# A change to a kernel

A Trainium2 kernel in Tile for eight cores. Each change is traced through the code before it is run; then its result is given, and at the end why.

## The inputs

From the reference program:

~~~python
kernel_name = 'mk_conv_preact_d1_conv_nchw512_d28a3c'
_drawn_inputs = setup_float32
def setup_float32(seed: int = 0):
    np.random.seed(seed)
    _w = jnp.asarray
    def _rec_inputs():
        import jax
        import jax.numpy as jnp
        _gk = jax.random.key(0)
        x = -0.0002928 + 1 * jax.random.normal(jax.random.fold_in(_gk, 1), (4, 512, 64, 32), jnp.float32)
        return x
    x = _rec_inputs()
    def _L0_conv_setup():
        import jax, jax.numpy as jnp
        import numpy as np
        HEADS = 8
        EPS = 1e-05
        def _layernorm(x, gamma, beta):
            mu = jnp.mean(x, axis=-1, keepdims=True)
            var = jnp.var(x, axis=-1, keepdims=True)
            return (x - mu) * jax.lax.rsqrt(var + EPS) * gamma + beta
        key = jax.random.key(0)
        ks = jax.random.split(key, 4)
        dim = 512
        x = jax.random.normal(ks[0], (4, dim, 64, 32), dtype=jnp.float32)
        w_qkv = jax.random.normal(ks[1], (dim, 3 * dim), dtype=jnp.float32) * dim ** (-0.5)
        b_qkv = jnp.zeros((3 * dim,), jnp.float32)
        w_out = jax.random.normal(ks[2], (dim, dim), dtype=jnp.float32) * dim ** (-0.5)
        b_out = jnp.zeros((dim,), jnp.float32)
        gamma1 = jnp.ones((dim,), jnp.float32)
        beta1 = jnp.zeros((dim,), jnp.float32)
        gamma2 = jnp.ones((dim,), jnp.float32)
        beta2 = jnp.zeros((dim,), jnp.float32)
        return {'x': x, 'w_qkv': w_qkv, 'b_qkv': b_qkv, 'w_out': w_out, 'b_out': b_out, 'gamma1': gamma1, 'beta1': beta1, 'gamma2': gamma2, 'beta2': beta2}
    _L0_conv_all = _L0_conv_setup()
    _L0_conv_in = {k: v for k, v in _L0_conv_all.items() if k in ('w_qkv', 'b_qkv', 'w_out', 'b_out', 'gamma1', 'beta1', 'gamma2', 'beta2', )}
    del _L0_conv_all
    return {
        "x": x,
        "L0_conv_w_qkv": _L0_conv_in["w_qkv"],
        "L0_conv_b_qkv": _L0_conv_in["b_qkv"],
        "L0_conv_w_out": _L0_conv_in["w_out"],
        "L0_conv_b_out": _L0_conv_in["b_out"],
        "L0_conv_gamma1": _L0_conv_in["gamma1"],
        "L0_conv_beta1": _L0_conv_in["beta1"],
        "L0_conv_gamma2": _L0_conv_in["gamma2"],
        "L0_conv_beta2": _L0_conv_in["beta2"],
    }
def setup_float32(seed=0):
    import zlib
    import numpy as np
    out = dict(_drawn_inputs(seed))
    spreads = {'L0_conv_b_qkv': (0.0, 0.1),
     'L0_conv_b_out': (0.0, 0.1),
     'L0_conv_gamma1': (1.0, 0.2),
     'L0_conv_beta1': (0.0, 0.1),
     'L0_conv_gamma2': (1.0, 0.2),
     'L0_conv_beta2': (0.0, 0.1)}
    factors = {}
    for name, (base, spread) in spreads.items():
        noise = np.random.default_rng([zlib.crc32(name.encode()), seed]).standard_normal(out[name].shape)
        drawn = base * np.exp(spread * noise) if base else spread * noise
        out[name] = jnp.asarray(drawn.astype(out[name].dtype))
    for name, factor in factors.items():
        out[name] = (out[name] * factor).astype(out[name].dtype)
    return out
def setup_inputs():
    return {k: jnp.asarray(v).astype(jnp.bfloat16) for k, v in setup_float32(0).items()}
~~~

## The kernel

This version passes the check below.

~~~python
from concourse import bass, mybir
from concourse.masks import make_identity
from concourse.replica_groups import get_cc_xor_peer_info
F32 = mybir.dt.float32
BF16 = mybir.dt.bfloat16
ACT = mybir.ActivationFunctionType
OP = mybir.AluOpType
ENG = mybir.EngineType
C = 512
CT = 4
TOK = 1024
DH = 64
NP = 4
KT = 8
NL = 4
LW = TOK // NL
CHUNKS = [(0, 256), (256, 256), (512, 256), (768, 128), (896, 128)]
NC_ = len(CHUNKS)
GROUPS = [list(range(8))]
SCALE = DH ** -0.5
def input_shard_spec():
    return {"x": (("core_a", "core_b"), None, "hbm", None)}
def kernel(tc, ins, outs):
    nc = tc.nc
    out = outs[0]
    x_d = ins["x"][0].rearrange("c f t -> c (f t)")
    out_d = out.rearrange("b (t p) f w -> b p t (f w)", p=128)
    with (
        tc.tile_pool(name="const", bufs=1) as cp,
        tc.tile_pool(name="work", bufs=2) as wp,
        tc.tile_pool(name="pt", bufs=12) as ptp,
        tc.tile_pool(name="sc", bufs=3, space=bass.MemoryType.PSUM) as scp,
        tc.tile_pool(name="acc", bufs=1, space=bass.MemoryType.PSUM) as accp,
        tc.tile_pool(name="tmp", bufs=1, space=bass.MemoryType.PSUM) as tmpp,
    ):
        x_sb = cp.tile([128, CT, TOK], BF16, name="x_sb")
        xh = cp.tile([128, CT, TOK], BF16, name="xh")
        res = x_sb
        wraw = cp.tile([128, CT, 3 * C], BF16, name="wraw")
        wg = cp.tile([128, CT, 3 * C], BF16, name="wg")
        woraw = cp.tile([128, CT, C], BF16, name="woraw")
        spare = wraw[:].rearrange("p t f -> p (t f)")
        wo = spare[:, 0:CT * C].rearrange("p (t f) -> p t f", t=CT)
        vecs = cp.tile([28, 128], BF16, name="vecs")
        vt = cp.tile([128, 28], F32, name="vt")
        vtb = cp.tile([128, 28], BF16, name="vtb")
        bvb = cp.tile([128, C], BF16, name="bvb")
        vbias = cp.tile([128, C], BF16, name="vbias")
        qb = cp.tile([128, NP], F32, name="qb")
        cvec = cp.tile([128, CT], F32, name="cvec")
        ident = cp.tile([128, 128], BF16, name="ident")
        ones = cp.tile([128, 512], BF16, name="ones")
        onec = cp.tile([128, 128], BF16, name="onec")
        gmat = cp.tile([128, 128], F32, name="gmat")
        eps = cp.tile([128, 1], F32, name="eps")
        stat = cp.tile([128, CT, 2], F32, name="stat")
        stat_r = cp.tile([128, CT, 2], F32, name="stat_r")
        ks = [[cp.tile([128, TOK], BF16, name=f"k{s}_{p}") for p in range(NP)] for s in "or"]
        vs = [[cp.tile([128, KT, 2, DH + 1], BF16, name=f"v{s}_{p}") for p in range(NP)] for s in "or"]
        qs = [cp.tile([128, TOK], BF16, name=f"q_{p}") for p in range(NP)]
        o_sb = [spare[:, 2048 + 4 * q0:2048 + 4 * (q0 + w)].rearrange("p (i f) -> p i f", f=C) for q0, w in CHUNKS]
        fin = [cp.tile([128, CT, w], BF16, name=f"fin{i}") for i, (_, w) in enumerate(CHUNKS)]
        allf = [cp.tile([128, 7, CT, w], BF16, name=f"allf{i}") for i, (_, w) in enumerate(CHUNKS)]
        shared = [stat_r[:]] + [t[:] for t in ks[1]] + [t[:] for t in vs[1]] + [t[:] for t in allf]
        nc.scalar.preload_act_table_set("natural_log_exp_and_others")
        with tc.collective(replica_groups=GROUPS, sems=2 + 2 * NP + NC_, shared_outs=shared) as cc:
            s_stat, s_k0b, *rest = cc.sems
            s_k, s_v, s_o = rest[:NP], rest[NP:2 * NP], rest[2 * NP:]
            def to_sibling(dst, src, sem):
                n = 0
                for arm in tc.SwitchCoreId([ENG.Pool], n=128):
                    peer = get_cc_xor_peer_info(arm.logical, 1)
                    n = peer.peer_dma_mask.bit_count()
                    cc.remote_dma(dst, src, remote_sem=sem, pid=peer.peer_pid,
                                  routing_id=peer.peer_routing_id, dma_engine_mask=peer.peer_dma_mask)
                cc.wait_inc(sem, n, acquire=[dst])
            def to_rank0(ci):
                q0, w = CHUNKS[ci]
                for arm in tc.SwitchCoreId([ENG.Pool, ENG.SP], n=128):
                    r = arm.logical % 8
                    base = arm.logical - r
                    if r:
                        peer = get_cc_xor_peer_info(arm.logical, r)
                        cc.remote_dma(allf[ci][:, r - 1], fin[ci][:], remote_sem=s_o[ci], pid=peer.peer_pid,
                                      routing_id=peer.peer_routing_id, dma_engine_mask=peer.peer_dma_mask)
                    else:
                        n = sum(get_cc_xor_peer_info(base + i, i).peer_dma_mask.bit_count() for i in range(1, 8))
                        nc.sync.dma_start(out=out_d[0, :, :, q0:q0 + w], in_=fin[ci][:])
                        cc.wait_inc(s_o[ci], n, acquire=[allf[ci][:]])
                        for i in range(1, 8):
                            off = TOK * (i % 2) + q0
                            nc.sync.dma_start(out=out_d[i // 2, :, :, off:off + w], in_=allf[ci][:, i - 1])
            for eng, t in ((nc.sync, 0), (nc.scalar, 3), (nc.sync, 1), (nc.scalar, 2)):
                eng.dma_start(out=x_sb[:, t, :], in_=x_d[128 * t:128 * (t + 1), :])
            wq_d = ins["L0_conv_w_qkv"].rearrange("(t p) f -> p t f", p=128)
            for i, n in ((0, "gamma1"), (1, "beta1")):
                nc.scalar.dma_start(out=vecs[4 * i:4 * i + 4, :], in_=ins["L0_conv_" + n].rearrange("(t p) -> t p", p=128))
            nc.scalar.dma_start(out=vecs[20:24, :], in_=ins["L0_conv_b_qkv"][0:C].rearrange("(t p) -> t p", p=128))
            for j in (1, 0, 2):
                nc.sync.dma_start(out=wraw[:, :, C * j:C * (j + 1)], in_=wq_d[:, :, C * j:C * (j + 1)])
            for i, n in ((2, "gamma2"), (3, "beta2"), (4, "b_out")):
                nc.sync.dma_start(out=vecs[4 * i:4 * i + 4, :], in_=ins["L0_conv_" + n].rearrange("(t p) -> t p", p=128))
            nc.sync.dma_start(out=bvb[:], in_=ins["L0_conv_b_qkv"][2 * C:3 * C].unsqueeze(0).partition_broadcast(128))
            nc.sync.dma_start(out=woraw[:], in_=ins["L0_conv_w_out"].rearrange("(t p) f -> p t f", p=128))
            nc.vector.memset(ones[:], 1.0)
            nc.vector.memset(onec[:], 1.0 / C)
            nc.vector.memset(eps[:], 1e-5)
            make_identity(nc, ident[:])
            nc.gpsimd.memset(gmat[:], 1.0 / 32.0)
            nc.gpsimd.affine_select(out=gmat[:], in_=gmat[:], compare_op=OP.is_ge, fill=0.0, base=0,
                                    pattern=[[-16, 8], [0, 16]], channel_multiplier=1)
            nc.gpsimd.affine_select(out=gmat[:], in_=gmat[:], compare_op=OP.is_ge, fill=0.0, base=15,
                                    pattern=[[16, 8], [0, 16]], channel_multiplier=-1)
            for p in range(NP):
                nc.gpsimd.memset(vs[0][p][:, :, :, DH:DH + 1], 1.0)
            gam1, bet1, gam2, bet2, bo, bq = (vt[:, 4 * i:4 * i + 4] for i in range(6))
            bet1b, bet2b = vtb[:, 4:8], vtb[:, 12:16]
            def tmp_ps(shape=(128, 512), dt=F32):
                return tmpp.tile(list(shape), dt, name="tmp")
            def scale_w(j, p0, p1, eng):
                for t in range(CT):
                    cs = slice(C * j + 128 * p0, C * j + 128 * p1)
                    if eng is nc.scalar:
                        nc.scalar.activation(wg[:, t, cs], wraw[:, t, cs], ACT.Copy, scale=gam1[:, t:t + 1])
                    else:
                        eng.tensor_scalar(wg[:, t, cs], wraw[:, t, cs], gam1[:, t:t + 1], None, OP.mult)
            def warm(n):
                ps = tmp_ps()
                for _ in range(n):
                    nc.tensor.matmul(ps[:], ones[:, 0:128], ones[:], start=True, stop=True)
            with tc.manual_schedule(engines={ENG.PE, ENG.Activation}):
                for t in range(3):
                    bs = wp.tile([128, 2, 6], F32, name="bs", bufs=3)
                    for j in range(2):
                        nc.vector.bn_stats(bs[:, j, :], x_sb[:, t, 512 * j:512 * (j + 1)])
                    nc.vector.bn_aggr(stat[:, t, :], bs[:])
                junk = xh[:, 0, :]
                nc.scalar.activation(junk, x_sb[:, 3, :], ACT.Copy, scale=1.0 / TOK, accum_out=stat[:, 3, 0:1])
                nc.scalar.activation(junk, x_sb[:, 3, :], ACT.Square, scale=1.0 / 32.0, accum_out=stat[:, 3, 1:2])
                msq = wp.tile([128, 3], F32, name="msq", bufs=1)
                nc.vector.tensor_tensor(msq[:], stat[:, 0:3, 0], stat[:, 0:3, 0], OP.mult)
                nc.vector.tensor_tensor(stat[:, 0:3, 1], stat[:, 0:3, 1], msq[:], OP.add)
                to_sibling(stat_r[:], stat[:], s_stat)
                def put_vecs(a, b):
                    pv = tmp_ps((128, 28), BF16)
                    nc.tensor.transpose(pv[:, 0:b], vecs[0:b, :], ident[0:b, 0:b])
                    nc.vector.tensor_copy(vtb[:, a:b], pv[:, a:b])
                    nc.vector.tensor_copy(vt[:, a:b], vtb[:, a:b])
                pv8 = tmp_ps((128, 28), BF16)
                nc.tensor.transpose(pv8[:, 0:8], vecs[0:8, :], ident[0:8, 0:8])
                nc.vector.tensor_copy(vtb[:, 0:8], pv8[:, 0:8])
                nc.vector.tensor_copy(vt[:, 0:8], vtb[:, 0:8])
                warm(8)
                scale_w(1, 0, 1, nc.scalar)
                scale_w(0, 0, 1, nc.scalar)
                warm(8)
                ssum = wp.tile([128, CT, 2], F32, name="ssum", bufs=1)
                nc.vector.tensor_tensor(ssum[:], stat[:], stat_r[:], OP.add)
                gp = tmp_ps((128, CT, 2))
                nc.tensor.matmul(gp[:].rearrange("p a b -> p (a b)"), gmat[:], ssum[:].rearrange("p a b -> p (a b)"), start=True, stop=True)
                gs = wp.tile([128, CT, 2], F32, name="gs", bufs=1)
                nc.vector.tensor_copy(gs[:], gp[:])
                gv = wp.tile([128, CT], F32, name="gv", bufs=1)
                nc.vector.tensor_tensor(gv[:], gs[:, :, 0], gs[:, :, 0], OP.mult)
                nc.vector.tensor_tensor(gv[:], gs[:, :, 1], gv[:], OP.subtract)
                ga = cp.tile([128, CT], F32, name="ga")
                gd = cp.tile([128, CT], F32, name="gd")
                nc.scalar.activation(ga[:], gv[:], ACT.Ln, bias=eps[:])
                nc.scalar.activation(ga[:], ga[:], ACT.Exp, scale=-0.5)
                nc.vector.scalar_tensor_tensor(gd[:], gs[:, :, 0], -1.0, ga[:], OP.mult, OP.mult)
                warm(6)
                ln = {}
                def ln_sums(j):
                    cs = slice(LW * j, LW * (j + 1))
                    gt = wp.tile([128, CT, LW], BF16, name="gt")
                    g2 = wp.tile([128, CT, LW], BF16, name="g2")
                    for t in range(CT):
                        nc.vector.tensor_scalar(gt[:, t, :], x_sb[:, t, cs], ga[:, t:t + 1], gd[:, t:t + 1], OP.mult, OP.add)
                        nc.scalar.activation(g2[:, t, :], x_sb[:, t, cs], ACT.Square, scale=ga[:, t:t + 1], bias=gd[:, t:t + 1])
                    st = tmp_ps((128, 2, LW))
                    for t in range(CT):
                        nc.tensor.matmul(st[:, 0, :], onec[:], gt[:, t, :], start=t == 0, stop=t == CT - 1)
                    for t in range(CT):
                        nc.tensor.matmul(st[:, 1, :], onec[:], g2[:, t, :], start=t == 0, stop=t == CT - 1)
                    mu = wp.tile([128, LW], BF16, name="mu")
                    m2 = wp.tile([128, LW], F32, name="m2")
                    rr = wp.tile([128, LW], BF16, name="rr")
                    nc.scalar.activation(m2[:], st[:, 0, :], ACT.Square)
                    nc.vector.tensor_copy(mu[:], st[:, 0, :])
                    nc.vector.tensor_tensor(m2[:], st[:, 1, :], m2[:], OP.subtract)
                    nc.scalar.activation(m2[:], m2[:], ACT.Ln, bias=eps[:])
                    nc.scalar.activation(rr[:], m2[:], ACT.Exp, scale=-0.5)
                    xc = wp.tile([128, CT, LW], BF16, name="xc")
                    for t in range(CT):
                        nc.vector.tensor_tensor(xc[:, t, :], gt[:, t, :], mu[:], OP.subtract)
                    ln[j] = (xc, rr)
                def kq0(j):
                    xc, rr = ln[j]
                    cs = slice(LW * j, LW * (j + 1))
                    ps = scp.tile([128, 1024], F32, name="sc")
                    for i, off in ((0, C), (1, 0)):
                        for t in range(CT):
                            nc.tensor.matmul(ps[:, 512 * i:512 * i + LW], wg[:, t, off:off + 128], xc[:, t, :], start=t == 0, stop=t == CT - 1)
                    nc.vector.tensor_tensor(ks[0][0][:, cs], ps[:, 0:LW], rr[:], OP.mult)
                    nc.vector.tensor_tensor(qs[0][:, cs], ps[:, 512:512 + LW], rr[:], OP.mult)
                    nc.vector.tensor_scalar(qs[0][:, cs], qs[0][:, cs], qb[:, 0:1], None, OP.add)
                    for t in range(CT):
                        nc.vector.tensor_tensor(xh[:, t, cs], xc[:, t, :], rr[:], OP.mult)
                    if j % 2 == 1:
                        h = slice(512 * (j // 2), 512 * (j // 2) + 512)
                        to_sibling(ks[1][0][:, h], ks[0][0][:, h], s_k[0] if j == 1 else s_k0b)
                def k_piece(p, j):
                    cs = slice(LW * j, LW * (j + 1))
                    ps = tmp_ps((128, LW))
                    for t in range(CT):
                        nc.tensor.matmul(ps[:], wg[:, t, C + 128 * p:C + 128 * (p + 1)], xh[:, t, cs], start=t == 0, stop=t == CT - 1)
                    nc.vector.tensor_copy(ks[0][p][:, cs], ps[:])
                    if j == NL - 1:
                        to_sibling(ks[1][p][:], ks[0][p][:], s_k[p])
                def q_piece(p, j):
                    cs = slice(LW * j, LW * (j + 1))
                    ps = tmp_ps((128, LW))
                    for t in range(CT):
                        nc.tensor.matmul(ps[:], wg[:, t, 128 * p:128 * (p + 1)], xh[:, t, cs], start=t == 0, stop=t == CT - 1)
                    nc.vector.tensor_scalar(qs[p][:, cs], ps[:], qb[:, p:p + 1], None, OP.add)
                def v_piece(p, j):
                    ps = tmp_ps((128, 2, 2, DH))
                    for i in range(2):
                        tt = 2 * j + i
                        for t in range(CT):
                            nc.tensor.matmul(ps[:, i].rearrange("p h d -> p (h d)"), xh[:, t, 128 * tt:128 * (tt + 1)],
                                             wg[:, t, 2 * C + 128 * p:2 * C + 128 * (p + 1)], start=t == 0, stop=t == CT - 1)
                    for i in range(2):
                        nc.vector.tensor_tensor(vs[0][p][:, 2 * j + i, :, 0:DH], ps[:, i],
                                                vbias[:, 128 * p:128 * (p + 1)].rearrange("p (h d) -> p h d", h=2), OP.add)
                    if j == NL - 1:
                        to_sibling(vs[1][p][:], vs[0][p][:], s_v[p])
                def nunits(c):
                    return 16 * CHUNKS[c][1] // 512
                accs = {}
                pts = {}
                def tiles_of(c, u):
                    n = 512 // CHUNKS[c][1]
                    s, k0 = divmod(n * u, KT)
                    return s, range(k0, k0 + n)
                def qk(n):
                    c, p, u = n
                    q0, w = CHUNKS[c]
                    s, kts = tiles_of(c, u)
                    ps = scp.tile([128, 1024], F32, name="sc")
                    for i, kt in enumerate(kts):
                        for hh in range(2):
                            rows = slice(64 * hh, 64 * hh + 64)
                            nc.tensor.matmul(ps[:, 512 * hh + w * i:512 * hh + w * (i + 1)], ks[s][p][rows, 128 * kt:128 * (kt + 1)],
                                             qs[p][rows, q0:q0 + w], start=True, stop=True)
                    pt = ptp.tile([128, 2, 512], BF16, name="pt")
                    nc.scalar.activation(pt[:].rearrange("p h k -> p (h k)"), ps[:], ACT.Exp, scale=SCALE)
                    pts[n] = pt
                def pv_(n):
                    c, p, u = n
                    q0, w = CHUNKS[c]
                    nq = w // 128
                    s, kts = tiles_of(c, u)
                    last = nunits(c) - 1
                    if u == 0:
                        accs[c, p] = accp.tile([128, nq, 2, DH + 1], F32, name="acc")
                    acc, pt = accs[c, p], pts.pop(n)
                    for i, kt in enumerate(kts):
                        for hh in range(2):
                            for qt in range(nq):
                                nc.tensor.matmul(acc[:, qt, hh, :], pt[:, hh, w * i + 128 * qt:w * i + 128 * (qt + 1)],
                                                 vs[s][p][:, kt, hh, :], start=u == 0 and i == 0 and hh == 0 and qt == 0,
                                                 stop=u == last and i == len(kts) - 1, skip_group_check=True)
                    if u == last:
                        rz = wp.tile([128, nq, 2, 1], F32, name="rz")
                        nc.vector.reciprocal(rz[:], acc[:, :, :, DH:DH + 1])
                        nc.vector.tensor_tensor(
                            o_sb[c][:, :, 128 * p:128 * (p + 1)].rearrange("p q (h d) -> p q h d", h=2),
                            acc[:, :, :, 0:DH], rz[:].to_broadcast([128, nq, 2, DH]), OP.mult)
                def finish_chunk(c):
                    q0, w = CHUNKS[c]
                    nq = w // 128
                    osb = o_sb[c]
                    on = wp.tile([128, nq, C], BF16, name="on")
                    onT = wp.tile([128, CT, w], BF16, name="onT")
                    mv = wp.tile([128, nq, 2], F32, name="mv")
                    rs = wp.tile([128, nq], F32, name="rs")
                    def stats():
                        for i in range(nq):
                            bs = wp.tile([128, 6], F32, name="bs2", bufs=4)
                            nc.vector.bn_stats(bs[:], osb[:, i, :])
                            nc.vector.bn_aggr(mv[:, i, :], bs[:])
                    def norm():
                        nc.scalar.activation(rs[:], mv[:, :, 1], ACT.Ln, bias=eps[:])
                        nc.scalar.activation(rs[:], rs[:], ACT.Exp, scale=-0.5)
                        for i in range(nq):
                            nc.vector.tensor_scalar(on[:, i, :], osb[:, i, :], mv[:, i, 0:1], rs[:, i:i + 1], OP.subtract, OP.mult)
                    def tr():
                        tp = tmp_ps((128, CT, w), BF16)
                        for i in range(nq):
                            for t in range(CT):
                                nc.tensor.transpose(tp[:, t, 128 * i:128 * (i + 1)], on[:, i, 128 * t:128 * (t + 1)], ident[:])
                        nc.vector.tensor_copy(onT[:], tp[:])
                    def proj(ct0, n):
                        ps = tmp_ps((128, n, w))
                        for i in range(n):
                            for t in range(CT):
                                nc.tensor.matmul(ps[:, i, :], wo[:, t, 128 * (ct0 + i):128 * (ct0 + i + 1)], onT[:, t, :], start=t == 0, stop=t == CT - 1)
                        nc.vector.tensor_tensor(fin[c][:, ct0:ct0 + n, :], ps[:], res[:, ct0:ct0 + n, q0:q0 + w], OP.add)
                        if ct0 + n == CT:
                            to_rank0(c)
                    n = 1 if w == 256 else 2
                    return [stats, norm, tr] + [lambda ct=ct: proj(ct, n) for ct in range(0, CT, n)]
                def prep_wo():
                    for t in range(CT):
                        nc.vector.tensor_scalar(wo[:, t, :], woraw[:, t, :], gam2[:, t:t + 1], None, OP.mult)
                    ps = tmp_ps((128, CT))
                    for m in range(CT):
                        for t in range(CT):
                            nc.tensor.matmul(ps[:, m:m + 1], woraw[:, t, 128 * m:128 * (m + 1)], bet2b[:, t:t + 1], start=t == 0, stop=t == CT - 1)
                    nc.vector.tensor_tensor(cvec[:], ps[:], bo, OP.add)
                    nc.vector.tensor_tensor(cvec[:], cvec[:], bet1, OP.add)
                def prep_res(t):
                    xg = wp.tile([128, TOK], BF16, name="xg")
                    nc.vector.tensor_scalar(xg[:], xh[:, t, :], gam1[:, t:t + 1], cvec[:, t:t + 1], OP.mult, OP.add)
                    nc.vector.tensor_tensor(res[:, t, :], xg[:], x_sb[:, t, :], OP.add)
                def prep_vecs():
                    put_vecs(8, 24)
                def prep_bias():
                    ps = tmp_ps((128, NP))
                    for m in range(NP):
                        for t in range(CT):
                            nc.tensor.matmul(ps[:, m:m + 1], wraw[:, t, 128 * m:128 * (m + 1)], bet1b[:, t:t + 1], start=t == 0, stop=t == CT - 1)
                    nc.vector.tensor_tensor(qb[:], ps[:], bq, OP.add)
                def prep_vbias():
                    ps = tmp_ps()
                    for t in range(CT):
                        nc.tensor.matmul(ps[:], bet1b[:, t:t + 1].to_broadcast([128, 128]), wraw[:, t, 2 * C:3 * C], start=t == 0, stop=t == CT - 1)
                    nc.vector.tensor_tensor(vbias[:], ps[:], bvb[:], OP.add)
                prep_vecs()
                prep_bias()
                ln_sums(0)
                kq0(0)
                ln_sums(1)
                qk((0, 0, 0))
                scale_w(2, 0, 1, nc.scalar)
                kq0(1)
                prep_vbias()
                qk((0, 0, 1))
                ln_sums(2)
                qk((1, 0, 0))
                qk((1, 0, 1))
                kq0(2)
                v_piece(0, 0)
                v_piece(0, 1)
                qk((0, 0, 2))
                ln_sums(3)
                qk((1, 0, 2))
                qk((2, 0, 0))
                kq0(3)
                v_piece(0, 2)
                v_piece(0, 3)
                qk((2, 0, 1))
                qk((2, 0, 2))
                head = [(0, 0, 0), (0, 0, 1), (1, 0, 0), (1, 0, 1), (0, 0, 2), (1, 0, 2), (2, 0, 0), (2, 0, 1), (2, 0, 2)]
                order = [(0, 0, 3), (1, 0, 3), (2, 0, 3)] + [(c, 0, u) for c in range(NC_) for u in range(nunits(c))
                                                            if not (c < 3 and u < 4)]
                order += [(c, p, u) for p in range(1, NP) for c in range(NC_) for u in range(nunits(c))]
                pv_order = [(c, p, u) for p in range(NP) for c in range(NC_) for u in range(nunits(c))]
                nb = (len(order) + 1) // 2
                done = set(head)
                fill = {}
                def put(j, f):
                    while j in fill:
                        j += 1
                    fill[j] = f
                    return j
                put(0, lambda: [scale_w(j, 1, NP, nc.vector) for j in (1, 2, 0)])
                for p in range(1, NP):
                    b = 11 + 16 * (p - 1)
                    seq = [lambda i=i, p=p: k_piece(p, i) for i in range(NL)]
                    seq += [lambda i=i, p=p: v_piece(p, i) for i in range(NL)]
                    seq += [lambda p=p: q_piece(p, 0)]
                    start, step = (1, 1) if p == 1 else (b - 13, 13 / 9)
                    for i, f in enumerate(seq):
                        put(int(start + step * i), f)
                    for i in range(1, NL):
                        put(b + 4 * i - 3, lambda i=i, p=p: q_piece(p, i))
                extra = [prep_wo] + [lambda t=t: prep_res(t) for t in range(CT)]
                for i, f in enumerate(extra):
                    put(22 + i, f)
                k = 0
                for j in range(nb + 40):
                    if k == len(pv_order) and j >= nb and not fill:
                        break
                    avail = set(done)
                    for n in order[2 * j:2 * j + 2]:
                        qk(n)
                        done.add(n)
                    f = fill.pop(j, None)
                    if f:
                        f()
                    lag = len(done) - k
                    m = 3 if (lag > 5 and not f) else 2
                    for _ in range(m):
                        if k < len(pv_order) and pv_order[k] in (avail if j < nb else done):
                            c, p, u = pv_order[k]
                            pv_(pv_order[k])
                            k += 1
                            if p == NP - 1 and u == nunits(c) - 1:
                                jj = j
                                for g in finish_chunk(c):
                                    jj = put(jj + 1, g)
~~~

## The check

Each version is built for the chip and then run in the instruction-level simulator with its race detector on. The run must end, and the outputs must be finite and agree with the reference within bounds. A version can fail by a data race, a semaphore race, a deadlock, NaN or inf, wrong values, a read of memory that it has not written, or a refusal by the build. The simulator fills memory that was never written with NaN and refuses most reads of bytes that still belong to an earlier tile. Tile gives a tile its slot at its first write; tiles of one tag take their slots in the order in which the code first writes them, while other ready work may be reordered; a deadlock over slots is found when the kernel is built. The race detector takes semaphore waits and drains, with what follows from them, as order. Queue order serves between TensorE's matmuls and transposes, except in the row-tile case below; on another engine it does not order a compute instruction's write after an earlier compute instruction's read, whatever the distance. It also counts as data races, when nothing orders them, two engines on one PSUM bank and 32-partition quadrant, reads included; two matmuls from different row tiles of one tiling mode into one bank and quadrant; and two Pool instructions in which different Q7 cores both read or both write the same 16 partitions, the cores being counted from each operand's start partition. A wait on an engine's compute instruction covers its earlier compute instructions. Most reads of SBUF or PSUM bytes last written under another tensor's name are refused, padding included.

## Change 1, to the kernel above

~~~diff
--- before.py
+++ after.py
@@ -1,5 +1,5 @@
+import numpy as np
 from concourse import bass, mybir
-from concourse.masks import make_identity
 from concourse.replica_groups import get_cc_xor_peer_info
 F32 = mybir.dt.float32
 BF16 = mybir.dt.bfloat16
@@ -49,6 +49,7 @@
         qb = cp.tile([128, NP], F32, name="qb")
         cvec = cp.tile([128, CT], F32, name="cvec")
         ident = cp.tile([128, 128], BF16, name="ident")
+        identf = cp.tile([128, 128], F32, name="identf")
         ones = cp.tile([128, 512], BF16, name="ones")
         onec = cp.tile([128, 128], BF16, name="onec")
         gmat = cp.tile([128, 128], F32, name="gmat")
@@ -63,9 +64,9 @@
         allf = [cp.tile([128, 7, CT, w], BF16, name=f"allf{i}") for i, (_, w) in enumerate(CHUNKS)]
         shared = [stat_r[:]] + [t[:] for t in ks[1]] + [t[:] for t in vs[1]] + [t[:] for t in allf]
         nc.scalar.preload_act_table_set("natural_log_exp_and_others")
-        with tc.collective(replica_groups=GROUPS, sems=2 + 2 * NP + NC_, shared_outs=shared) as cc:
+        with tc.collective(replica_groups=GROUPS, sems=2 + 2 * NP + 2 * NC_, shared_outs=shared) as cc:
             s_stat, s_k0b, *rest = cc.sems
-            s_k, s_v, s_o = rest[:NP], rest[NP:2 * NP], rest[2 * NP:]
+            s_k, s_v, s_n, s_f = rest[:NP], rest[NP:2 * NP], rest[2 * NP:2 * NP + NC_], rest[2 * NP + NC_:]
             def to_sibling(dst, src, sem):
                 n = 0
                 for arm in tc.SwitchCoreId([ENG.Pool], n=128):
@@ -81,38 +82,37 @@
                     base = arm.logical - r
                     if r:
                         peer = get_cc_xor_peer_info(arm.logical, r)
-                        cc.remote_dma(allf[ci][:, r - 1], fin[ci][:], remote_sem=s_o[ci], pid=peer.peer_pid,
+                        cc.remote_dma(allf[ci][:, r - 1], fin[ci][:], remote_sem=(s_n if r < 4 else s_f)[ci], pid=peer.peer_pid,
                                       routing_id=peer.peer_routing_id, dma_engine_mask=peer.peer_dma_mask)
                     else:
-                        n = sum(get_cc_xor_peer_info(base + i, i).peer_dma_mask.bit_count() for i in range(1, 8))
                         nc.sync.dma_start(out=out_d[0, :, :, q0:q0 + w], in_=fin[ci][:])
-                        cc.wait_inc(s_o[ci], n, acquire=[allf[ci][:]])
-                        for i in range(1, 8):
-                            off = TOK * (i % 2) + q0
-                            nc.sync.dma_start(out=out_d[i // 2, :, :, off:off + w], in_=allf[ci][:, i - 1])
-            for eng, t in ((nc.sync, 0), (nc.scalar, 3), (nc.sync, 1), (nc.scalar, 2)):
+                        for sem, rs in ((s_n[ci], range(1, 4)), (s_f[ci], range(4, 8))):
+                            n = sum(get_cc_xor_peer_info(base + i, i).peer_dma_mask.bit_count() for i in rs)
+                            cc.wait_inc(sem, n, acquire=[allf[ci][:, rs[0] - 1:rs[-1]]])
+                            for i in rs:
+                                off = TOK * (i % 2) + q0
+                                nc.sync.dma_start(out=out_d[i // 2, :, :, off:off + w], in_=allf[ci][:, i - 1])
+            for eng, t in ((nc.sync, 0), (nc.scalar, 1), (nc.sync, 3), (nc.scalar, 2)):
                 eng.dma_start(out=x_sb[:, t, :], in_=x_d[128 * t:128 * (t + 1), :])
             wq_d = ins["L0_conv_w_qkv"].rearrange("(t p) f -> p t f", p=128)
             for i, n in ((0, "gamma1"), (1, "beta1")):
                 nc.scalar.dma_start(out=vecs[4 * i:4 * i + 4, :], in_=ins["L0_conv_" + n].rearrange("(t p) -> t p", p=128))
-            nc.scalar.dma_start(out=vecs[20:24, :], in_=ins["L0_conv_b_qkv"][0:C].rearrange("(t p) -> t p", p=128))
             for j in (1, 0, 2):
                 nc.sync.dma_start(out=wraw[:, :, C * j:C * (j + 1)], in_=wq_d[:, :, C * j:C * (j + 1)])
-            for i, n in ((2, "gamma2"), (3, "beta2"), (4, "b_out")):
-                nc.sync.dma_start(out=vecs[4 * i:4 * i + 4, :], in_=ins["L0_conv_" + n].rearrange("(t p) -> t p", p=128))
             nc.sync.dma_start(out=bvb[:], in_=ins["L0_conv_b_qkv"][2 * C:3 * C].unsqueeze(0).partition_broadcast(128))
             nc.sync.dma_start(out=woraw[:], in_=ins["L0_conv_w_out"].rearrange("(t p) f -> p t f", p=128))
+            grp = np.arange(128) // 16
+            nc.gpsimd.dma_start(out=identf[:], in_=nc.inline_tensor(np.eye(128, dtype=np.float32), name="ident_c")[:])
+            nc.gpsimd.dma_start(out=gmat[:], in_=nc.inline_tensor(((grp[:, None] == grp[None, :]) / 32.0).astype(np.float32), name="gmat_c")[:])
+            nc.gpsimd.dma_start(out=vecs[20:24, :], in_=ins["L0_conv_b_qkv"][0:C].rearrange("(t p) -> t p", p=128))
+            for i, n in ((2, "gamma2"), (3, "beta2"), (4, "b_out")):
+                nc.gpsimd.dma_start(out=vecs[4 * i:4 * i + 4, :], in_=ins["L0_conv_" + n].rearrange("(t p) -> t p", p=128))
             nc.vector.memset(ones[:], 1.0)
             nc.vector.memset(onec[:], 1.0 / C)
             nc.vector.memset(eps[:], 1e-5)
-            make_identity(nc, ident[:])
-            nc.gpsimd.memset(gmat[:], 1.0 / 32.0)
-            nc.gpsimd.affine_select(out=gmat[:], in_=gmat[:], compare_op=OP.is_ge, fill=0.0, base=0,
-                                    pattern=[[-16, 8], [0, 16]], channel_multiplier=1)
-            nc.gpsimd.affine_select(out=gmat[:], in_=gmat[:], compare_op=OP.is_ge, fill=0.0, base=15,
-                                    pattern=[[16, 8], [0, 16]], channel_multiplier=-1)
             for p in range(NP):
-                nc.gpsimd.memset(vs[0][p][:, :, :, DH:DH + 1], 1.0)
+                nc.vector.memset(vs[0][p][:, :, :, DH:DH + 1], 1.0)
+            nc.vector.tensor_copy(ident[:], identf[:])
             gam1, bet1, gam2, bet2, bo, bq = (vt[:, 4 * i:4 * i + 4] for i in range(6))
             bet1b, bet2b = vtb[:, 4:8], vtb[:, 12:16]
             def tmp_ps(shape=(128, 512), dt=F32):
@@ -146,69 +146,71 @@
                     nc.tensor.transpose(pv[:, 0:b], vecs[0:b, :], ident[0:b, 0:b])
                     nc.vector.tensor_copy(vtb[:, a:b], pv[:, a:b])
                     nc.vector.tensor_copy(vt[:, a:b], vtb[:, a:b])
-                pv8 = tmp_ps((128, 28), BF16)
-                nc.tensor.transpose(pv8[:, 0:8], vecs[0:8, :], ident[0:8, 0:8])
-                nc.vector.tensor_copy(vtb[:, 0:8], pv8[:, 0:8])
-                nc.vector.tensor_copy(vt[:, 0:8], vtb[:, 0:8])
-                warm(8)
-                scale_w(1, 0, 1, nc.scalar)
-                scale_w(0, 0, 1, nc.scalar)
-                warm(8)
+                put_vecs(0, 8)
+                scale_w(1, 0, 1, nc.vector)
+                scale_w(0, 0, 1, nc.vector)
+                ps = tmp_ps()
+                for _ in range(6):
+                    nc.tensor.matmul(ps[:], ones[:, 0:128], x_sb[:, 2, 0:512], start=True, stop=True)
                 ssum = wp.tile([128, CT, 2], F32, name="ssum", bufs=1)
                 nc.vector.tensor_tensor(ssum[:], stat[:], stat_r[:], OP.add)
                 gp = tmp_ps((128, CT, 2))
                 nc.tensor.matmul(gp[:].rearrange("p a b -> p (a b)"), gmat[:], ssum[:].rearrange("p a b -> p (a b)"), start=True, stop=True)
-                gs = wp.tile([128, CT, 2], F32, name="gs", bufs=1)
-                nc.vector.tensor_copy(gs[:], gp[:])
                 gv = wp.tile([128, CT], F32, name="gv", bufs=1)
-                nc.vector.tensor_tensor(gv[:], gs[:, :, 0], gs[:, :, 0], OP.mult)
-                nc.vector.tensor_tensor(gv[:], gs[:, :, 1], gv[:], OP.subtract)
                 ga = cp.tile([128, CT], F32, name="ga")
                 gd = cp.tile([128, CT], F32, name="gd")
+                nc.scalar.activation(gv[:], gp[:, :, 0], ACT.Square)
+                nc.vector.tensor_tensor(gv[:], gp[:, :, 1], gv[:], OP.subtract)
                 nc.scalar.activation(ga[:], gv[:], ACT.Ln, bias=eps[:])
                 nc.scalar.activation(ga[:], ga[:], ACT.Exp, scale=-0.5)
-                nc.vector.scalar_tensor_tensor(gd[:], gs[:, :, 0], -1.0, ga[:], OP.mult, OP.mult)
-                warm(6)
+                nc.vector.scalar_tensor_tensor(gd[:], gp[:, :, 0], -1.0, ga[:], OP.mult, OP.mult)
                 ln = {}
-                def ln_sums(j):
+                def ln_g(j):
                     cs = slice(LW * j, LW * (j + 1))
                     gt = wp.tile([128, CT, LW], BF16, name="gt")
                     g2 = wp.tile([128, CT, LW], BF16, name="g2")
-                    for t in range(CT):
+                    for t in range(2):
+                        nc.scalar.activation(g2[:, t, :], x_sb[:, t, cs], ACT.Square, scale=ga[:, t:t + 1], bias=gd[:, t:t + 1])
+                    for t in (2, 3, 0, 1):
                         nc.vector.tensor_scalar(gt[:, t, :], x_sb[:, t, cs], ga[:, t:t + 1], gd[:, t:t + 1], OP.mult, OP.add)
-                        nc.scalar.activation(g2[:, t, :], x_sb[:, t, cs], ACT.Square, scale=ga[:, t:t + 1], bias=gd[:, t:t + 1])
+                    nc.vector.tensor_tensor(g2[:, 2:4, :], gt[:, 2:4, :], gt[:, 2:4, :], OP.mult)
+                    ln[j] = [gt, g2]
+                def ln_sum(j):
+                    gt, g2 = ln[j]
                     st = tmp_ps((128, 2, LW))
-                    for t in range(CT):
-                        nc.tensor.matmul(st[:, 0, :], onec[:], gt[:, t, :], start=t == 0, stop=t == CT - 1)
-                    for t in range(CT):
-                        nc.tensor.matmul(st[:, 1, :], onec[:], g2[:, t, :], start=t == 0, stop=t == CT - 1)
+                    for t in (2, 3, 0, 1):
+                        nc.tensor.matmul(st[:, 0, :], onec[:], gt[:, t, :], start=t == 2, stop=t == 1)
+                    for t in (0, 1, 2, 3):
+                        nc.tensor.matmul(st[:, 1, :], onec[:], g2[:, t, :], start=t == 0, stop=t == 3)
                     mu = wp.tile([128, LW], BF16, name="mu")
                     m2 = wp.tile([128, LW], F32, name="m2")
+                    nc.scalar.activation(m2[:], st[:, 0, :], ACT.Square)
+                    nc.scalar.activation(mu[:], st[:, 0, :], ACT.Copy)
+                    nc.vector.tensor_tensor(st[:, 1, :], st[:, 1, :], m2[:], OP.subtract)
+                    xc = wp.tile([128, CT, LW], BF16, name="xc")
+                    nc.vector.tensor_tensor(xc[:], gt[:], mu[:].unsqueeze(1).to_broadcast([128, CT, LW]), OP.subtract)
+                    ln[j] = [st, xc]
+                def ln_rstd(j):
+                    st, xc = ln[j]
                     rr = wp.tile([128, LW], BF16, name="rr")
-                    nc.scalar.activation(m2[:], st[:, 0, :], ACT.Square)
-                    nc.vector.tensor_copy(mu[:], st[:, 0, :])
-                    nc.vector.tensor_tensor(m2[:], st[:, 1, :], m2[:], OP.subtract)
-                    nc.scalar.activation(m2[:], m2[:], ACT.Ln, bias=eps[:])
-                    nc.scalar.activation(rr[:], m2[:], ACT.Exp, scale=-0.5)
-                    xc = wp.tile([128, CT, LW], BF16, name="xc")
-                    for t in range(CT):
-                        nc.vector.tensor_tensor(xc[:, t, :], gt[:, t, :], mu[:], OP.subtract)
-                    ln[j] = (xc, rr)
+                    nc.scalar.activation(st[:, 1, :], st[:, 1, :], ACT.Ln, bias=eps[:])
+                    nc.scalar.activation(rr[:], st[:, 1, :], ACT.Exp, scale=-0.5)
+                    ln[j] = [xc, rr]
                 def kq0(j):
-                    xc, rr = ln[j]
+                    xc, rr = ln.pop(j)
                     cs = slice(LW * j, LW * (j + 1))
                     ps = scp.tile([128, 1024], F32, name="sc")
                     for i, off in ((0, C), (1, 0)):
                         for t in range(CT):
                             nc.tensor.matmul(ps[:, 512 * i:512 * i + LW], wg[:, t, off:off + 128], xc[:, t, :], start=t == 0, stop=t == CT - 1)
+                    nc.vector.tensor_tensor(qs[0][:, cs], ps[:, 512:512 + LW], rr[:], OP.mult)
                     nc.vector.tensor_tensor(ks[0][0][:, cs], ps[:, 0:LW], rr[:], OP.mult)
-                    nc.vector.tensor_tensor(qs[0][:, cs], ps[:, 512:512 + LW], rr[:], OP.mult)
                     nc.vector.tensor_scalar(qs[0][:, cs], qs[0][:, cs], qb[:, 0:1], None, OP.add)
-                    for t in range(CT):
-                        nc.vector.tensor_tensor(xh[:, t, cs], xc[:, t, :], rr[:], OP.mult)
                     if j % 2 == 1:
                         h = slice(512 * (j // 2), 512 * (j // 2) + 512)
                         to_sibling(ks[1][0][:, h], ks[0][0][:, h], s_k[0] if j == 1 else s_k0b)
+                    for t in range(CT):
+                        nc.gpsimd.tensor_tensor(xh[:, t, cs], xc[:, t, :], rr[:], OP.mult)
                 def k_piece(p, j):
                     cs = slice(LW * j, LW * (j + 1))
                     ps = tmp_ps((128, LW))
@@ -337,58 +339,71 @@
                     for t in range(CT):
                         nc.tensor.matmul(ps[:], bet1b[:, t:t + 1].to_broadcast([128, 128]), wraw[:, t, 2 * C:3 * C], start=t == 0, stop=t == CT - 1)
                     nc.vector.tensor_tensor(vbias[:], ps[:], bvb[:], OP.add)
-                prep_vecs()
+                put_vecs(8, 24)
                 prep_bias()
-                ln_sums(0)
+                ln_g(0)
+                warm(5)
+                ln_sum(0)
+                ln_g(1)
+                ln_rstd(0)
                 kq0(0)
-                ln_sums(1)
+                ln_sum(1)
                 qk((0, 0, 0))
-                scale_w(2, 0, 1, nc.scalar)
+                ln_g(2)
+                ln_rstd(1)
                 kq0(1)
+                ln_sum(2)
+                qk((0, 0, 1))
+                ln_g(3)
+                ln_rstd(2)
+                qk((1, 0, 0))
+                kq0(2)
+                scale_w(2, 0, 1, nc.vector)
                 prep_vbias()
-                qk((0, 0, 1))
-                ln_sums(2)
-                qk((1, 0, 0))
                 qk((1, 0, 1))
-                kq0(2)
+                ln_sum(3)
+                qk((0, 0, 2))
+                ln_rstd(3)
+                qk((1, 0, 2))
+                kq0(3)
                 v_piece(0, 0)
                 v_piece(0, 1)
-                qk((0, 0, 2))
-                ln_sums(3)
-                qk((1, 0, 2))
                 qk((2, 0, 0))
-                kq0(3)
+                qk((2, 0, 1))
                 v_piece(0, 2)
                 v_piece(0, 3)
-                qk((2, 0, 1))
-                qk((2, 0, 2))
-                head = [(0, 0, 0), (0, 0, 1), (1, 0, 0), (1, 0, 1), (0, 0, 2), (1, 0, 2), (2, 0, 0), (2, 0, 1), (2, 0, 2)]
-                order = [(0, 0, 3), (1, 0, 3), (2, 0, 3)] + [(c, 0, u) for c in range(NC_) for u in range(nunits(c))
-                                                            if not (c < 3 and u < 4)]
-                order += [(c, p, u) for p in range(1, NP) for c in range(NC_) for u in range(nunits(c))]
-                pv_order = [(c, p, u) for p in range(NP) for c in range(NC_) for u in range(nunits(c))]
-                nb = (len(order) + 1) // 2
+                head = [(0, 0, 0), (0, 0, 1), (1, 0, 0), (1, 0, 1), (0, 0, 2), (1, 0, 2), (2, 0, 0), (2, 0, 1)]
+                order = [(0, 0, 3), (1, 0, 3), (2, 0, 2), (2, 0, 3)] + [(c, 0, u) for c in range(3) for u in range(4, 8)]
+                order += [(c, p, u) for p in range(1, NP) for c in range(3) for u in range(8)]
+                order += [(c, p, u) for c in (3, 4) for p in range(NP) for u in range(4)]
+                pv_order = [(c, p, u) for p in range(NP) for c in range(3) for u in range(8)]
+                pv_order += [(c, p, u) for c in (3, 4) for p in range(NP) for u in range(4)]
+                nb = len(order) // 2
                 done = set(head)
                 fill = {}
-                def put(j, f):
-                    while j in fill:
+                load = {}
+                def put(j, f, cost=1):
+                    while load.get(j, 0) + cost > 1:
                         j += 1
-                    fill[j] = f
+                    load[j] = load.get(j, 0) + cost
+                    fill.setdefault(j, []).append(f)
                     return j
-                put(0, lambda: [scale_w(j, 1, NP, nc.vector) for j in (1, 2, 0)])
+                put(0, lambda: [scale_w(j, 1, NP, nc.vector) for j in (1, 2, 0)], 0)
                 for p in range(1, NP):
-                    b = 11 + 16 * (p - 1)
+                    b = 8 + 12 * (p - 1)
                     seq = [lambda i=i, p=p: k_piece(p, i) for i in range(NL)]
                     seq += [lambda i=i, p=p: v_piece(p, i) for i in range(NL)]
-                    seq += [lambda p=p: q_piece(p, 0)]
-                    start, step = (1, 1) if p == 1 else (b - 13, 13 / 9)
+                    seq.insert(5, lambda p=p: q_piece(p, 0))
+                    start, step = (0, 0.8) if p == 1 else (b - 10, 10 / 9)
                     for i, f in enumerate(seq):
                         put(int(start + step * i), f)
-                    for i in range(1, NL):
+                    for i in range(1, 3):
                         put(b + 4 * i - 3, lambda i=i, p=p: q_piece(p, i))
-                extra = [prep_wo] + [lambda t=t: prep_res(t) for t in range(CT)]
-                for i, f in enumerate(extra):
-                    put(22 + i, f)
+                put(26, prep_wo, 0)
+                for t in range(CT):
+                    put(27 + t, lambda t=t: prep_res(t), 0)
+                for p in range(NP):
+                    put(32 + p, lambda p=p: q_piece(p, 3))
                 k = 0
                 for j in range(nb + 40):
                     if k == len(pv_order) and j >= nb and not fill:
@@ -397,17 +412,24 @@
                     for n in order[2 * j:2 * j + 2]:
                         qk(n)
                         done.add(n)
-                    f = fill.pop(j, None)
-                    if f:
+                    fs = fill.pop(j, [])
+                    for f in fs:
                         f()
                     lag = len(done) - k
-                    m = 3 if (lag > 5 and not f) else 2
+                    m = 3 if (lag > 5 and load.get(j, 0) == 0) else 2
                     for _ in range(m):
                         if k < len(pv_order) and pv_order[k] in (avail if j < nb else done):
                             c, p, u = pv_order[k]
                             pv_(pv_order[k])
                             k += 1
                             if p == NP - 1 and u == nunits(c) - 1:
-                                jj = j
-                                for g in finish_chunk(c):
-                                    jj = put(jj + 1, g)
+                                if c < NC_ - 1:
+                                    st_, nm, tr, *pj = finish_chunk(c)
+                                    put(j + 1, st_, 0)
+                                    put(j + 2, nm, 0)
+                                    jj = put(j + 3, tr, 0.9)
+                                    for g in pj:
+                                        jj = put(jj + 1, g)
+                                else:
+                                    for g in finish_chunk(c):
+                                        g()
~~~

### Trace

1. Hunks in order.
- Imports: `numpy` in, `make_identity` out. New tile `identf` (F32, 512 B per partition).
- Collective semaphores go from 2+8+5 = 15 to 2+8+10 = 20; `s_o` splits into `s_n`, `s_f`.
- `to_rank0`: two waits and two batches of output DMAs.
- `x_sb`, `vecs`, `gmat` and identity loads move; the ones columns of `vs[0]` move to the vector engine.
- Prologue: `scale_w` on vector, six matmuls on `x_sb`, `gs` removed, `gp` read directly.
- `ln_sums` becomes `ln_g`, `ln_sum`, `ln_rstd`; `st` (tag `tmp`, one buffer) lives longer. `kq0` forms `xh` on Pool.
- Head order, `order`, `pv_order`, `put`, fill steps and `finish_chunk` placement change.

2. Space. Const: up to `woraw` 45056; small tiles up to `stat_r`, `identf` included, reach 50272; `ks` 66656; `vs` 83296; `qs` 91488; `fin` 99680; `allf` 157024; `ga`, `gd` 157088. Work: `gt`, `g2`, `xc` 12288; `mu`, `m2`, `rr` 4096; `on`, `onT`, `xg` 12288; small ones 608; together 29280. `pt` 24576. The total is 210944 B. The Trainium skill's SBUF page leaves about 208 KiB, so about 1,900 B remain. PSUM stays at 6 + 1 + 1 banks.

3. Constants. `identf` and `gmat` come by DMA from `nc.inline_tensor`, whose body is not printed. `grp[:, None] == grp[None, :]` over 32 gives 1/32 inside each 16-partition group, as the two `affine_select` calls did. `nc.vector.tensor_copy(ident[:], identf[:])` writes `ident` before `put_vecs(0, 8)` reads it. `vecs` rows 0:8 are loaded for the first transpose, and 8:24 (gamma2, beta2, b_out, b_qkv) by Pool DMAs before `put_vecs(8, 24)` in code order. Every row read has a writer.

4. Output semaphores. Do the two waits count exactly what arrives? `(s_n if r < 4 else s_f)[ci]` sends ranks 1..3 to `s_n` and 4..7 to `s_f`; the waits sum masks over `range(1, 4)` and `range(4, 8)`. The acquires are `allf[:, 0:3]` and `allf[:, 3:7]`, and the DMAs after each read slices 0..2 and 3..6. Each semaphore has one wait per chunk. Indices and counts match.

5. Group statistics. `gp[:, :, 0]` is squared by the scalar engine into `gv`; the vector engine then subtracts `gv` from `gp[:, :, 1]`, one PSUM input. `gd` takes `gp[:, :, 0]` and SBUF `ga`. The chain `gv`, `ga`, `gd` orders the engines on that bank by data.

6. `st` in `ln_sum`. The first group runs t = 2, 3, 0, 1 with start at 2 and stop at 1; the second runs 0..3. Its start clears the bank's bits, but the first group is already complete, so its data stays. Could the scalar `Copy` of `st[:, 0, :]` into `mu` collide with the vector subtract on `st[:, 1, :]`? The data edge on `m2` covers only `Square`, not the copy. Both accesses are to one tile and one bank, however, and the framework serializes a same-bank pair of two engines within a tensor. The subtract writes F32 to PSUM with `m2` in SBUF, which is legal.

7. One `tmp` buffer. Does PE, in written order, need a new `tmp` before `ln_rstd(j)` has freed `st`? Between `ln_sum(0)` and `ln_rstd(0)`: `ln_g(1)`. Between 1 and 1: `qk((0,0,0))`, `ln_g(2)`. For 2: `qk((0,0,1))`, `ln_g(3)`. For 3: `qk((0,0,2))`. None takes `tmp`; `prep_vbias` comes after `ln_rstd(2)` and before `ln_sum(3)`. No cycle forms.

8. Two-buffer tags. `gt`(2) is written in `ln_g(2)`, after `ln_sum(0)` made the last read of `gt`(0). `xc`(2) needs Pool's `xh` of trip 0, `xc`(3) that of trip 1. Trip 1's Pool work follows `to_sibling(... s_k[0] ...)`, so it may stand behind the sibling's arrival. The sibling's send needs its own `kq0(0)` and `kq0(1)` key products, which depend on neither trip 3 nor that later Pool work, and it sends before it waits. The added delay closes no loop across cores.

9. Pool `tensor_tensor` reads `xc`, `rr` and writes `xh`, all SBUF BF16 at partition 0, so each Q7 core keeps its own 16 partitions. `xh[:, 0, :]` was `junk` on the scalar engine; that is an ordinary tracked write after write.

10. Head readiness. `qk((0,0,0))` needs columns 0..255 (`kq0(0)`); `(0,0,1)`, `(1,0,0)`, `(1,0,1)` need up to 511 (`kq0(1)`); `(0,0,2)`, `(1,0,2)` need keys to 767 and `(2,0,0)`, `(2,0,1)` queries to 767 (`kq0(2)`). All precede. The `sc` slots: the fourth tile, `qk((0,0,1))`, needs `kq0(0)` freed, whose `rr` comes from the earlier `ln_rstd(0)`.

11. `pt` has 12 slots. Head leaves 8. j=0: 10, two consumed, 8. j=1: 10, then `(0,0,2)`, `(0,0,3)`, 8. j=2 adds two, 10; the next is `(0,0,4)`, not in `avail`, so nothing is consumed. j=3: 12, then `(0,0,4)`, `(0,0,5)` go, 10. j=4 to j=7 peak at 12 again. From p=1 on both orders agree and at least two are consumed while this lag lasts. A thirteenth live tile never arises.

12. Fill. `order` has 120 entries, nb = 60; p=1 starts at step 8, p=2 at 20, p=3 at 32, chunk 3 at 44, chunk 4 at 52. Within a step `qk` runs before its fills. p=1: k at 0..3, v0 at 4, q0 at 5, v1..v3 at 6..8; q1 at 9 for step 12, q2 at 13 for step 16. `pv_((0,1,0))` has index 24, about step 12, after v3. p=2: k at 10, 11, 12, 14, q0 at 16, v3 at 19. p=3: k at 22, 23, 24, 26, q0 at 28, v3 at 31. `q_piece(p, 3)` lands at 32, 34, 35, 36, before 44; for p=0 it recomputes the same queries.

13. Overlays. `scale_w(1..3)` is first in step 0's list at cost 0, before any `o_sb` write into `wraw`; `prep_wo` at 26 follows it, and `prep_res` at 27..30 follows `cvec`. Projections come later than both.

14. Tail. Do the finishing pieces overtake one another? Each chunk's `tr` and projections take later free steps; chunk 3 ends `pv_` near 53 to 56, chunk 4 near 61, where its pieces run inline. `on`, `onT` have two buffers. The loop runs to 99 and breaks only when `fill` is empty, so nothing is dropped.

15. Weighing. No place leaves a missing writer, an uncounted increment or a slot cycle. The riskiest new access is the shared bank of `st`; same-bank serialization orders its engines, and `ln_rstd(j)` standing before the next `tmp` user closes the slot question. The body of `inline_tensor` and the margin of about 1,900 B are the residual doubt. Forecast: it passes.

Verdict before the run: it passes the check (chance of passing: 80 in 100).

### Result

The version passed the check.

## Why change 1 passed

A near version read memory that it had not written, or went out of bounds:

~~~text
concourse.bass_interp.WorkerFailure: Worker process crashed during simulation: 3 (exit code 1), 4 (exit code 1), 5 (exit code 1), 6 (exit code 1), 7 (exit code 1), 8 (exit code 1)
Worker 3 raised RuntimeError: Attempt to read data for sbuf tensor vt_118 (id: 12) accessed memory that's uninitialized
(The other workers' errors are in this exception's `raised`, and on stderr.)
~~~

From that version to this one:

~~~diff
--- before.py
+++ after.py
@@ -340,4 +340,5 @@
                         nc.tensor.matmul(ps[:], bet1b[:, t:t + 1].to_broadcast([128, 128]), wraw[:, t, 2 * C:3 * C], start=t == 0, stop=t == CT - 1)
                     nc.vector.tensor_tensor(vbias[:], ps[:], bvb[:], OP.add)
+                put_vecs(8, 24)
                 prep_bias()
                 ln_g(0)
@@ -399,6 +400,5 @@
                     for i in range(1, 3):
                         put(b + 4 * i - 3, lambda i=i, p=p: q_piece(p, i))
-                put(26, lambda: put_vecs(8, 24), 0)
-                put(27, prep_wo, 0.5)
+                put(26, prep_wo, 0)
                 for t in range(CT):
                     put(27 + t, lambda t=t: prep_res(t), 0)
~~~

The easiest place to break was the read of `vt` in `prep_bias`: `nc.vector.tensor_tensor(qb[:], ps[:], bq, OP.add)`, where `bq` is `vt[:, 20:24]`. Before that point `put_vecs(0, 8)` fills only columns 0 to 7 of `vt` and `vtb`. The line that keeps it right is `put_vecs(8, 24)`, written directly before `prep_bias()`. Its `nc.vector.tensor_copy(vt[:, a:b], vtb[:, a:b])` fills columns 8 to 23, from rows that the Pool DMAs load earlier in the code.

The near version lacked that line and instead had `put(26, lambda: put_vecs(8, 24), 0)`. That call runs in the fill loop, long after `prep_bias()`. Its run ended with `sbuf tensor vt_118` read uninitialized. The message names the tensor and not the reading instruction, but the code leaves one reader: `bq` in `prep_bias` is the only read of `vt` beyond column 7 that the near version writes before the deferred call.

The other differing line, `put(27, prep_wo, 0.5)` against `put(26, prep_wo, 0)`, has no part in that message. By the printed `put`, steps 27 to 31 already carry cost 1, so a cost of 0.5 would move `prep_wo` to step 32, after `prep_res` reads `cvec` at 27 to 30. At cost 0 it stays at 26, before them.

The deciding rule is the check's: memory must be written before it is read. Moving the call later suits `gam2` and `bo`, first read in `prep_wo` at step 26, but not `bq`, which shares the same `put_vecs` range.

On a chip. No chip run of this version is shown, and a pass in the simulator leaves that open.

The trace in hindsight. The forecast was right. Step 3 came closest: it placed the `vecs` loads before `put_vecs(8, 24)`, but its "Every row read has a writer" concerns `vecs`. No step set `prep_bias`'s read of `bq` against the write of `vt[:, 20:24]`.

Step 8 is false in supposing Pool work "may stand behind the sibling's arrival": `cc.wait_inc` only declares a gain and by default holds no engine. Later accesses to the acquired `ks[1]` buffer wait; Pool's `xh` work does not.

The byte sums (210944, with about 1,900 to spare), the fill steps and the semaphore counts recount correctly. Step 3 left the body of `nc.inline_tensor` unseen; the pass settles that doubt and the space margin for the build and simulator.

To carry over. When a call that fills several column ranges of a tile is moved or deferred, list every slice taken from that range and find its first reader; the earliest one, here `bq` in `prep_bias`, sets the latest place for the call.
